# A change to a kernel

A Trainium2 kernel in Tile for eight cores. Each change is traced through the code before it is run; then its result is given, and at the end why.

## The inputs

From the reference program:

~~~python
kernel_name = 'mk_xattn_seq_d2_seqx_r4_68b0c5'
~~~

The reference program's inputs, by name, type and shape, before any split over the cores:

~~~text
x: bfloat16 [32, 128, 1024]
ctx_4096: bfloat16 [32, 128, 1024]
L0_xattn_wq_rgb: bfloat16 [128, 128]
L0_xattn_wk_rgb: bfloat16 [128, 128]
L0_xattn_wv_rgb: bfloat16 [128, 128]
L0_xattn_wq_point: bfloat16 [128, 128]
L0_xattn_wk_point: bfloat16 [128, 128]
L0_xattn_wv_point: bfloat16 [128, 128]
L0_xattn_proj_r2p: bfloat16 [128, 128]
L0_xattn_proj_p2r: bfloat16 [128, 128]
L1_xattn_Wq: bfloat16 [128, 128]
L1_xattn_bq: bfloat16 [128]
L1_xattn_Wk: bfloat16 [128, 128]
L1_xattn_bk: bfloat16 [128]
L1_xattn_Wv: bfloat16 [128, 128]
L1_xattn_bv: bfloat16 [128]
L1_xattn_Wo: bfloat16 [128, 128]
L1_xattn_bo: bfloat16 [128]
L1_xattn_gn_w: bfloat16 [128]
L1_xattn_gn_b: bfloat16 [128]
~~~

## The kernel

This version passes the check below.

~~~python
import concourse.bass as bass
import concourse.tile as tile
from concourse import mybir
from concourse.libnrt import PhysicalAddress, get_dma_mask_from_physical, logical_to_physical_core_id
BF = mybir.dt.bfloat16
F32 = mybir.dt.float32
AF = mybir.ActivationFunctionType
ALU = mybir.AluOpType
AX = mybir.AxisListType
GROUP = [list(range(8))]
POOL, SP = mybir.EngineType.Pool, mybir.EngineType.SP
PE, DVE, ACT = mybir.EngineType.PE, mybir.EngineType.DVE, mybir.EngineType.Activation
NB, C, L, D = 4, 128, 1024, 16
NEG = -1.0e30
EPS = 1e-5
TRACE = (0, 1, 2, 3)
EARLY = (0,)
PREFILL = ()
SCHEDULE = """
f@512 f@512 f@512 f@512 f@512 0.ya 0.yb 0.yae@V 0.ybe@V 0.xa bq@V 0.GYa 0.xae@V W1 0.GYb hi@V W1e@A 0.xb lo@V
1.M12 0.GXa mh@V 0.xbe@A 0.gye@V 0.M12 W2 0.sbke@V 0.VV 0.M1 0.GXb W2e@A 0.vse@V 0.M2 0.gxe@V 0.S3 1.yt 0.r3@V
0.UU 0.e3@A 0.GXX 1.yte@V 0.ue@A 1.xt 0.gxxe@A 0.c3@V 0.S12 0.n3@A W3 1.xte@V 1.GY W3e@A 0.r12@V 1.GX 1.gye@V
0.e2@A 1.sbke@V P 0.DD 0.e1@A 2.yt 0.cb@V 0.dde@V Pe@A 0.ca@V 0.nb@V 0.Q0 1.gxe@A 0.N0 0.na@V 0.QQ 2.yte@V 1.UU
0.BA 0.qqe@A 0.BB 1.VV 2.xt 0.bbe@A 0.c1e@V 1.vse@V 1.ue@A 0.N1 0.cLe@V 1.M1 0.c1p@V 2.xte@A 1.M2 0.c1q@V 1.S12
0.nte@V 1.S3 2.GY 1.r12@V 1.r3@V 0.ZZ 1.e1@A 2.gye@V 0.O0 1.e3@A 0.s0@V 0.t1@V 1.e2@A 1.ca@V 2.VV 0.tt@V 0.O1
0.v0@A 1.cb@V 1.c3@V 0.AV 1.nb@V 1.na@A 1.n3@V 1.Q0 2.GX 0.v1@A 0.nv@V 0.dwe@V 2.sbke@V 0.ln@A 1.BA 2.vse@V
1.DD 1.BB 1.GXX 0.rs@A 2.gxe@V 1.dde@A 0.sce@V 1.bbe@A 0.bie@V 1.QQ 1.N0 1.gxxe@A 0.E0@V 2.UU 1.qqe@A 3.yt
1.c1e@V 2.ue@V 1.N1 2.M1 3.yte@A 1.cLe@V 2.M2 1.nte@V 2.S3 3.Q0 2.M12 2.S12 1.c1q@V 1.c1p@V 2.r3@V 1.ZZ 2.r12@V
2.e3@A 1.O0 1.t1@V 2.e2@A 1.s0@V 1.tt@V 1.O1 2.e1@A 2.cb@V 2.c3@V 1.AV 2.nb@V 2.n3@A 2.ca@V 3.GY 1.nv@V 1.dwe@V
1.ln@A 2.DD 2.na@V 3.xt 3.gye@A 2.dde@V 1.rs@A 1.bie@V 2.BA 2.BB 3.VV 1.sce@V 2.GXX 2.bbe@A 3.vse@V 1.E1@A
1.E0@V 2.Q0 2.QQ 3.M12 2.qqe@A 3.xte@V 3.M1 2.gxxe@A 2.N0 2.N1 2.c1e@V 2.nte@V 3.GX 2.cLe@V 2.c1p@V 2.c1q@V
3.sbke@V 2.ZZ 3.gxe@A 3.M2 3.UU 2.t1@V 3.S3 2.O0 2.s0@V 3.ue@A 2.tt@V 3.S12 3.r3@V 2.AV 3.r12@V 3.e3@A 2.O1
2.nv@V 3.e2@A 3.c3@V 2.dwe@V 3.GXX 3.n3@V 2.ln@A 3.cb@V 3.e1@A 3.DD 3.nb@V 2.rs@A 3.dde@A 3.ca@V 2.bie@V
3.gxxe@A 3.QQ 3.na@A 2.sce@V 3.N0 2.E0@V 2.E1@A 3.BA 3.BB 3.qqe@A 3.bbe@V 3.c1e@V 3.N1 3.cLe@V 3.c1p@V 3.c1q@V
3.nte@V 3.O0 3.ZZ 3.O1 3.t1@V 3.s0@V 3.tt@V 3.AV 3.dwe@V 3.nv@V 3.ln@A 3.rs@A 3.sce@V 3.bie@V 3.E0@V 3.E1@A
"""
def input_shard_spec():
    s = (("core_a", "core_b", "hbm"), None, None)
    return {"x": s, "ctx_4096": s}
def route(arm, r):
    phys = logical_to_physical_core_id(arm.logical - arm.logical % 8 + r, arm.node_id_4)
    pa = PhysicalAddress.from_phys(phys, node_id=arm.node_id_4)
    return dict(pid=pa.pnc, routing_id=pa.rid, dma_engine_mask=get_dma_mask_from_physical(arm.pa.phys, phys))
ARRIVALS = (
    ((1,), (2,), (4, 3), (5,), (6,), (7,)),
    ((1,), (2,), (3, 4), (5, 6), (7,)),
    ((1, 2), (3, 4, 5), (6, 7)),
    ((1, 2), (3, 4, 5), (6, 7)),
)
def sem_of(b, r):
    return sum(map(len, ARRIVALS[:b])) + next(i for i, g in enumerate(ARRIVALS[b]) if r in g)
def col(ap):
    return ap.rearrange("(p o) -> p o", o=1)
def row(ap):
    return ap.rearrange("(o p) -> o p", o=1)
def flat2(ap):
    return ap.rearrange("p a c -> p (a c)")
def kernel(tc, ins, outs):
    nc = tc.nc
    x, y, out = ins["x"], ins["ctx_4096"], outs[0]
    L0 = lambda n: ins["L0_xattn_" + n]
    L1 = lambda n: ins["L1_xattn_" + n]
    s1, s3 = D ** -0.5, C ** -0.5
    V, S, T, G, Y = nc.vector, nc.scalar, nc.tensor, nc.gpsimd, nc.sync
    with (
        tc.sbuf_pool(name="const", bufs=1) as cp,
        tc.sbuf_pool(name="io", bufs=1) as io,
        tc.sbuf_pool(name="junk", bufs=2) as jp,
        tc.psum_pool(name="pst", bufs=2) as pst,
        tc.psum_pool(name="psc", bufs=6) as psc,
    ):
        yt = [io.tile([C, L], BF, name=f"y{b}") for b in range(NB)]
        xt = [io.tile([C, L], BF, name=f"x{b}") for b in range(NB)]
        ot = [io.tile([C, L], BF, name=f"o{b}") for b in range(NB)]
        recv = [[io.tile([C, L], BF, name=f"recv{b}_{r}") for r in range(1, 8)] for b in range(NB)]
        xyT = [cp.tile([C, 8, 258], BF, name=f"xyT{i}") for i in range(NB)]
        warm = cp.tile([C, 512], BF, name="warm")
        V.memset(warm[:], 0.0)
        for t in xyT:
            V.memset(t[:, :, 128:129], 1.0)
        ident = cp.tile([C, C], BF, name="ident")
        G.memset(ident[:], 1.0)
        G.affine_select(out=ident[:], in_=ident[:], pattern=[[-1, C]], compare_op=ALU.is_equal, fill=0.0, base=0, channel_multiplier=1)
        W = {}
        def load(eng, name, src):
            t = cp.tile([C, C], BF, name="w_" + name)
            eng.dma_start(out=t[:], in_=src)
            W[name] = t
        bqc = cp.tile([C, 1], BF, name="bqc")
        bqL = cp.tile([C, 1], F32, name="bqL")
        bqb = cp.tile([C, C], BF, name="bqb")
        bkb = cp.tile([C, C], BF, name="bkb")
        bvc = cp.tile([C, 1], BF, name="bvc")
        prm = cp.tile([C, 3], BF, name="prm")
        S.preload_act_table_set("natural_log_exp_and_others")
        for t, src in ((yt[0], y), (xt[0], x)):
            for q, h in ((Y, slice(0, 512)), (S, slice(512, 1024))):
                q.dma_start(out=t[:, h], in_=src[0, :, h])
        load(Y, "wq", L1("Wq")[:, :])
        load(S, "wk", L1("Wk")[:, :])
        G.dma_start(out=bqc[:], in_=col(L1("bq")))
        G.dma_start(out=bkb[:], in_=row(L1("bk")).broadcast_to([C, C]))
        G.dma_start(out=bqb[:], in_=row(L1("bq")).broadcast_to([C, C]))
        load(Y, "wqr", L0("wq_rgb")[:, :])
        load(Y, "wkr", L0("wk_rgb")[:, :])
        load(Y, "wkp", L0("wk_point")[:, :])
        load(Y, "wqp", L0("wq_point")[:, :])
        Y.dma_start(out=yt[1][:], in_=y[1])
        Y.dma_start(out=xt[1][:], in_=x[1])
        load(Y, "wo", L1("Wo")[:, :])
        load(Y, "wv", L1("Wv")[:, :])
        load(Y, "pp", L0("proj_p2r")[:, :])
        load(Y, "pr", L0("proj_r2p")[:, :])
        load(Y, "wvp", L0("wv_point")[:, :])
        load(Y, "wvr", L0("wv_rgb")[:, :])
        for b in range(2, NB):
            Y.dma_start(out=yt[b][:], in_=y[b])
            Y.dma_start(out=xt[b][:], in_=x[b])
        maskb = cp.tile([C, 8, 16], BF, name="maskb")
        G.memset(maskb[:], 0.0)
        G.affine_select(out=maskb[:], in_=maskb[:], pattern=[[-16, 8], [0, 16]], compare_op=ALU.is_ge, fill=NEG, base=0, channel_multiplier=1)
        G.affine_select(out=maskb[:], in_=maskb[:], pattern=[[16, 8], [0, 16]], compare_op=ALU.is_ge, fill=NEG, base=15, channel_multiplier=-1)
        mrow = flat2(maskb[:])
        G.dma_start(out=bvc[:], in_=col(L1("bv")))
        for i, n in enumerate(["bo", "gn_w", "gn_b"]):
            G.dma_start(out=prm[:, i:i + 1], in_=col(L1(n)))
        avg = cp.tile([C, C], F32, name="avg")
        G.memset(avg[:], 1.0 / (C * L))
        epsc = cp.tile([C, 1], F32, name="epsc")
        G.memset(epsc[:], EPS)
        ii = cp.tile([C, 2, C], BF, name="ii")
        for i in range(2):
            G.tensor_copy(out=ii[:, i, :], in_=ident[:])
        prm32 = cp.tile([C, 3], F32, name="prm32")
        G.tensor_copy(out=prm32[:], in_=prm[:])
        bo32, gw32, gb32 = (prm32[:, i:i + 1] for i in range(3))
        mhi = cp.tile([C, C], BF, name="mhi")
        klo = cp.tile([C, C], BF, name="klo")
        hi = cp.tile([C, C], BF, name="hi")
        def group(*mms):
            for p, q in zip(mms, mms[1:]):
                tc.add_manual_dep(q.ins, p.ins.name, mybir.DependencyInfo(mybir.DependencyClass.NoSync, mybir.DependencyReason.DATA), reason="bank order")
        def mm(out, lhsT, rhs, start=False, stop=True):
            return T.matmul(out=out, lhsT=lhsT, rhs=rhs, start=start, stop=stop, skip_group_check=True)
        def bank():
            return psc.tile([C, 512], F32, name="psc", tag="psc")
        def tbank():
            return pst.tile([C, 8, C], BF, name="psT", tag="psT")
        def copy(eng, out, in_):
            (S.copy if eng == "A" else V.tensor_copy)(out=out, in_=in_)
        def scaled(eng, out, in_, k):
            if eng == "A":
                S.mul(out=out, in_=in_, mul=k)
            else:
                V.tensor_scalar(out=out, in0=in_, scalar1=k, scalar2=None, op0=ALU.mult)
        K = {}
        WG = dict(W1=("wq", "wk"), W2=("wqr", "wkr", "wqp", "wkp"), W3=("pp", "pr", "wo", "wv"))
        for names in WG.values():
            t = cp.tile([C, len(names), C], BF, name="wT_" + names[0])
            K[names[0]] = t
            for i, n in enumerate(names):
                K[n + "T"] = t[:, i, :]
        wvP = cp.tile([C, 2, C], BF, name="wvP")
        class Const:
            pass
        for g, names in WG.items():
            def pe(self, eng, g=g, names=names):
                ps = tbank()
                setattr(self, "ps" + g, ps)
                for i, n in enumerate(names):
                    T.transpose(out=ps[:, i, :], in_=W[n][:], identity=ident[:])
            def ev(self, eng, g=g, names=names):
                copy(eng, K[names[0]][:], getattr(self, "ps" + g)[:, 0:len(names), :])
            setattr(Const, g, pe)
            setattr(Const, g + "e", ev)
        class Consts(Const):
            def __init__(self):
                self.dps = bank()
            def f(self, eng):
                T.matmul(out=self.dps[:, 0:int(eng)], lhsT=warm[:, 0:128], rhs=warm[:, 0:int(eng)], start=True, stop=True)
            def bq(self, eng):
                V.tensor_scalar(out=bqL[:], in0=bqc[:], scalar1=L * s3, scalar2=None, op0=ALU.mult)
            def hi(self, eng):
                V.tensor_scalar(out=hi[:], in0=bkb[:], scalar1=bqL[:], scalar2=None, op0=ALU.mult)
            def lo(self, eng):
                V.scalar_tensor_tensor(out=klo[:], in0=bkb[:], scalar=bqL[:], in1=hi[:], op0=ALU.mult, op1=ALU.subtract)
            def mh(self, eng):
                V.tensor_tensor(out=mhi[:], in0=mrow, in1=hi[:], op=ALU.add)
            def P(self, eng):
                self.pps = bank()
                T.matmul(out=self.pps[:, 0:128], lhsT=K["wvT"], rhs=W["pp"][:], start=True, stop=True)
                T.matmul(out=self.pps[:, 128:256], lhsT=K["wvT"], rhs=W["pr"][:], start=True, stop=True)
            def Pe(self, eng):
                copy(eng, flat2(wvP[:]), self.pps[:, 0:256])
        class Batch:
            def __init__(self, b):
                self.b, self.yx = b, xyT[b]
                t = lambda shape, dt, n: cp.tile(shape, dt, name=f"{n}{b}")
                self.gy, self.gx = (t([C, 129], BF, n) for n in ("gy", "gx"))
                self.gxxs, self.vs, self.sbk, self.dd = (t([C, C], BF, n) for n in ("gxx", "vs", "sbk", "dd"))
                self.u, self.bb, self.qq, self.nt = (t([C, 2, C], BF, n) for n in ("u", "bb", "qq", "nt"))
                self.a, self.an = (t([C, 3, C], BF, n) for n in ("a", "an"))
                self.c1, self.cL, self.c2, self.cc, self.tmp = (t([C, 1], F32, n)[:] for n in ("c1", "cL", "c2", "cc", "tmp"))
                self.nm, self.r, self.ri, self.stt = (t([C, 3], F32, n) for n in ("nm", "r", "ri", "stt"))
                self.fin = t([C, 8], F32, "fin")
                self.n1, self.n2 = self.nt[:, 0, :], self.nt[:, 1, :]
                self.sx, self.sy = self.gx[:, 128:129], self.gy[:, 128:129]
                self.t = {}
                self.o = [None, None]
                self.ob = None
                self.qmm = []
            def tr(self, key, src, lo, hi):
                ps = self.t[key] = tbank()
                for k in range(lo, hi):
                    T.transpose(out=ps[:, k - lo, :], in_=src[:, k * C:(k + 1) * C], identity=ident[:])
            def tre(self, eng, key, base, lo, hi):
                copy(eng, self.yx[:, lo:hi, base:base + 128], self.t[key][:, 0:hi - lo, :])
            def yt(self, eng): self.tr("yt", yt[self.b], 0, 8)
            def xt(self, eng): self.tr("xt", xt[self.b], 0, 8)
            def yte(self, eng): self.tre(eng, "yt", 0, 0, 8)
            def xte(self, eng): self.tre(eng, "xt", 129, 0, 8)
            def ya(self, eng): self.tr("ya", yt[self.b], 0, 4)
            def yb(self, eng): self.tr("yb", yt[self.b], 4, 8)
            def xa(self, eng): self.tr("xa", xt[self.b], 0, 4)
            def xb(self, eng): self.tr("xb", xt[self.b], 4, 8)
            def yae(self, eng): self.tre(eng, "ya", 0, 0, 4)
            def ybe(self, eng): self.tre(eng, "yb", 0, 4, 8)
            def xae(self, eng): self.tre(eng, "xa", 129, 0, 4)
            def xbe(self, eng): self.tre(eng, "xb", 129, 4, 8)
            def gram(self, ps, l, r0, r1, lo=0, hi=8):
                for k in range(lo, hi):
                    T.matmul(out=ps[:, 0:r1 - r0], lhsT=self.yx[:, k, l:l + 128], rhs=self.yx[:, k, r0:r1], start=k == 0, stop=k == 7)
            def GY(self, eng):
                self.gps = bank()
                self.gram(self.gps, 0, 0, 129)
            def GYa(self, eng):
                self.gps = bank()
                self.gram(self.gps, 0, 0, 129, 0, 4)
            def GYb(self, eng): self.gram(self.gps, 0, 0, 129, 4, 8)
            def gye(self, eng):
                scaled(eng, self.gy[:], self.gps[:, 0:129], s3)
            def sbke(self, eng):
                if eng == "A":
                    S.activation(out=self.sbk[:], in_=bkb[:], func=AF.Copy, scale=self.sy)
                else:
                    V.tensor_scalar(out=self.sbk[:], in0=bkb[:], scalar1=self.sy, scalar2=None, op0=ALU.mult)
            def GX(self, eng):
                self.xps = bank()
                self.gram(self.xps, 129, 0, 129)
            def GXa(self, eng):
                self.xps = bank()
                self.gram(self.xps, 129, 0, 129, 0, 4)
            def GXb(self, eng): self.gram(self.xps, 129, 0, 129, 4, 8)
            def gxe(self, eng):
                scaled(eng, self.gx[:], self.xps[:, 0:129], s3)
            def GXX(self, eng):
                self.xxps = bank()
                self.gram(self.xxps, 129, 129, 257)
            def gxxe(self, eng):
                scaled(eng, self.gxxs[:], self.xxps[:, 0:128], s3)
            def M1(self, eng):
                self.s3 = bank()
                T.matmul(out=self.s3[:, 0:128], lhsT=ident[:], rhs=klo[:], start=True, stop=False)
                T.matmul(out=self.s3[:, 0:128], lhsT=ident[:], rhs=mhi[:], start=False, stop=False)
            def M2(self, eng):
                T.matmul(out=self.s3[:, 0:128], lhsT=K["wqT"], rhs=self.sbk[:], start=False, stop=False)
            def VV(self, eng):
                self.vps = bank()
                T.matmul(out=self.vps[:, 0:128], lhsT=self.gy[:, 0:128], rhs=K["wqT"], start=True, stop=True)
            def vse(self, eng):
                V.scalar_tensor_tensor(out=self.vs[:], in0=bqb[:], scalar=self.sy, in1=self.vps[:, 0:128], op0=ALU.mult, op1=ALU.add)
            def S3(self, eng):
                T.matmul(out=self.s3[:, 0:128], lhsT=self.vs[:], rhs=K["wkT"], start=False, stop=True)
            def UU(self, eng):
                self.ups = bank()
                T.matmul(out=self.ups[:, 0:256], lhsT=self.gx[:, 0:128], rhs=flat2(K["wqr"][:, 0:2, :]), start=True, stop=True)
            def ue(self, eng):
                scaled(eng, flat2(self.u[:]), self.ups[:, 0:256], s1 / s3)
            def M12(self, eng):
                self.s12 = bank()
                self.ms = [mm(self.s12[:, 0:128], ident[:], mrow, start=True), mm(self.s12[:, 128:256], ident[:], mrow)]
            def S12(self, eng):
                group(*self.ms, mm(self.s12[:, 0:128], self.u[:, 0, :], K["wkpT"]), mm(self.s12[:, 128:256], K["wqpT"], self.u[:, 1, :]))
            def r3(self, eng):
                V.tensor_reduce(out=self.nm[:, 2:3], in_=self.s3[:, 0:128], axis=AX.X, op=ALU.max, negate=True)
            def r12(self, eng):
                V.tensor_reduce(out=self.nm[:, 0:2], in_=self.s12[:, 0:256].rearrange("p (a c) -> p a c", a=2), axis=AX.X, op=ALU.max, negate=True)
            def soft(self, i, ps):
                S.activation(out=self.a[:, i, :], in_=ps, func=AF.Exp, bias=self.nm[:, i:i + 1], scale=1.0, accum_out=self.r[:, i:i + 1])
            def e3(self, eng): self.soft(2, self.s3[:, 0:128])
            def e1(self, eng): self.soft(0, self.s12[:, 0:128])
            def e2(self, eng): self.soft(1, self.s12[:, 128:256])
            def norm(self, eng, i):
                if eng == "A":
                    S.activation(out=self.an[:, i, :], in_=self.a[:, i, :], func=AF.Copy, scale=self.ri[:, i:i + 1])
                else:
                    V.tensor_scalar(out=self.an[:, i, :], in0=self.a[:, i, :], scalar1=self.ri[:, i:i + 1], scalar2=None, op0=ALU.mult)
            def c3(self, eng): V.reciprocal(out=self.ri[:, 2:3], in_=self.r[:, 2:3])
            def c12(self, eng): V.reciprocal(out=self.ri[:, 0:2], in_=self.r[:, 0:2])
            def ca(self, eng): V.reciprocal(out=self.ri[:, 0:1], in_=self.r[:, 0:1])
            def cb(self, eng): V.reciprocal(out=self.ri[:, 1:2], in_=self.r[:, 1:2])
            def n3(self, eng): self.norm(eng, 2)
            def na(self, eng): self.norm(eng, 0)
            def nb(self, eng): self.norm(eng, 1)
            def DD(self, eng):
                self.dps = bank()
                T.matmul(out=self.dps[:, 0:128], lhsT=self.an[:, 2, :], rhs=K["woT"], start=True, stop=True)
            def dde(self, eng):
                copy(eng, self.dd[:], self.dps[:, 0:128])
            def BA(self, eng):
                self.bps = bank()
                self.ba = mm(self.bps[:, 0:128], self.an[:, 0, :], W["wvp"][:], start=True)
            def BB(self, eng):
                group(self.ba, mm(self.bps[:, 128:256], self.an[:, 1, :], W["wvr"][:]))
            def bbe(self, eng):
                copy(eng, flat2(self.bb[:]), self.bps[:, 0:256])
            def Q0(self, eng):
                self.qps = bank()
                self.qmm = [mm(self.qps[:, 0:256], ident[:], flat2(K["pp"][:, 0:2, :]), start=True)]
            def QQ(self, eng):
                pre = bool(self.qmm)
                if not pre:
                    self.qps = bank()
                group(
                    *self.qmm,
                    mm(self.qps[:, 0:128], wvP[:, 0, :], self.dd[:], start=not pre),
                    mm(self.qps[:, 128:256], wvP[:, 1, :], self.dd[:]),
                    mm(self.qps[:, 256:257], self.dd[:], bvc[:]),
                )
            def qqe(self, eng):
                if self.qmm:
                    copy(eng, flat2(self.qq[:]), self.qps[:, 0:256])
                else:
                    V.tensor_tensor(out=flat2(self.qq[:]), in0=self.qps[:, 0:256], in1=flat2(K["pp"][:, 0:2, :]), op=ALU.add)
            def c1e(self, eng):
                V.tensor_tensor(out=self.c1, in0=self.qps[:, 256:257], in1=bo32, op=ALU.add)
            def cLe(self, eng):
                V.tensor_scalar(out=self.cL, in0=self.c1, scalar1=float(L), scalar2=None, op0=ALU.mult)
            def N0(self, eng):
                self.nps = bank()
                pre = [mm(self.nps[:, 0:256], ident[:], flat2(ii[:]), start=True)] if self.b in PREFILL else []
                self.nmm = pre + [mm(self.nps[:, 0:128], W["wv"][:], self.dd[:], start=not pre), mm(self.nps[:, 128:256], W["wv"][:], self.dd[:])]
                group(*self.nmm)
            def N1(self, eng):
                group(
                    self.nmm[-1],
                    mm(self.nps[:, 0:128], self.bb[:, 1, :], self.qq[:, 1, :]),
                    mm(self.nps[:, 128:256], self.bb[:, 0, :], self.qq[:, 0, :]),
                )
            def nte(self, eng):
                if self.b in PREFILL:
                    copy(eng, flat2(self.nt[:]), self.nps[:, 0:256])
                else:
                    V.tensor_tensor(out=flat2(self.nt[:]), in0=self.nps[:, 0:256], in1=flat2(ii[:]), op=ALU.add)
            def ZZ(self, eng):
                self.zps = z = bank()
                if self.b in TRACE:
                    gxy = self.gx[:, 0:128]
                    group(
                        mm(z[:, 128:256], gxy, self.n1, start=True),
                        mm(z[:, 0:1], self.n1, self.sx),
                        mm(z[:, 128:256], gxy, self.n1),
                        mm(z[:, 0:1], self.n2, self.sy),
                        mm(z[:, 128:256], self.gy[:, 0:128], self.n2),
                        mm(z[:, 256:384], self.gxxs[:], self.n1),
                    )
                else:
                    T.matmul(out=z[:, 0:1], lhsT=self.n1, rhs=self.sx, start=True, stop=False)
                    T.matmul(out=z[:, 0:1], lhsT=self.n2, rhs=self.sy, start=False, stop=True)
            def s0(self, eng):
                V.scalar_tensor_tensor(out=self.stt[:, 0:1], in0=self.zps[:, 0:1], scalar=1.0 / s3, in1=self.cL, op0=ALU.mult, op1=ALU.add)
            def c1p(self, eng):
                V.tensor_scalar(out=self.c2, in0=self.c1, scalar1=2.0 / s3, scalar2=None, op0=ALU.mult)
            def c1q(self, eng):
                V.tensor_tensor(out=self.cc, in0=self.c1, in1=self.cL, op=ALU.mult)
            def t1(self, eng):
                V.tensor_scalar(out=self.tmp, in0=self.zps[:, 0:1], scalar1=self.c2, scalar2=self.cc, op0=ALU.mult, op1=ALU.add)
            def tt(self, eng):
                junk = jp.tile([C, 2, C], BF, name="junk")
                V.tensor_tensor_reduce(out=junk[:], in0=self.zps[:, 128:384].rearrange("p (a c) -> p a c", a=2), in1=self.nt[:, ::-1, :], scale=1.0 / s3, scalar=self.tmp, op0=ALU.mult, op1=ALU.add, accum_out=self.stt[:, 1:2])
            def om(self, h):
                ps = self.o[h] = bank()
                sl = slice(h * 512, (h + 1) * 512)
                T.matmul(out=ps[:], lhsT=self.n1, rhs=xt[self.b][:, sl], start=True, stop=False)
                T.matmul(out=ps[:], lhsT=self.n2, rhs=yt[self.b][:, sl], start=False, stop=True)
            def O0(self, eng): self.om(0)
            def O1(self, eng): self.om(1)
            def sq(self, h):
                junk = jp.tile([C, 512], BF, name="junksq")
                S.activation(out=junk[:], in_=self.o[h][:], func=AF.Square, bias=self.c1, scale=1.0, accum_out=self.stt[:, 1 + h:2 + h])
            def q0(self, eng): self.sq(0)
            def q1(self, eng): self.sq(1)
            def AV(self, eng):
                T.matmul(out=self.zps[:, 400:402], lhsT=avg[:], rhs=self.stt[:, 0:2], start=True, stop=True)
                if self.b not in TRACE:
                    mm(self.zps[:, 401:402], avg[:], self.stt[:, 2:3])
                self.mean, self.e2 = self.zps[:, 400:401], self.zps[:, 401:402]
                self.nvar, self.lnv, self.rstd, self.dw, self.sc, self.bi = (self.fin[:, i:i + 1] for i in range(6))
            def nv(self, eng):
                V.tensor_scalar(out=self.nvar, in0=self.mean, scalar1=self.mean, scalar2=self.e2, op0=ALU.mult, op1=ALU.subtract)
            def ln(self, eng):
                S.activation(out=self.lnv, in_=self.nvar, func=AF.Ln, scale=-1.0, bias=epsc[:])
            def dwe(self, eng):
                V.tensor_scalar(out=self.dw, in0=self.c1, scalar1=self.mean, scalar2=gw32, op0=ALU.subtract, op1=ALU.mult)
            def rs(self, eng):
                S.activation(out=self.rstd, in_=self.lnv, func=AF.Exp, scale=-0.5)
            def sce(self, eng):
                V.tensor_scalar(out=self.sc, in0=self.rstd, scalar1=gw32, scalar2=None, op0=ALU.mult)
            def bie(self, eng):
                V.tensor_scalar(out=self.bi, in0=self.rstd, scalar1=self.dw, scalar2=gb32, op0=ALU.mult, op1=ALU.add)
            def early(self, eng, h):
                if self.ob is None:
                    self.ob = cp.tile([C, L], BF, name=f"ob{self.b}")
                copy(eng, self.ob[:, h * 512:(h + 1) * 512], self.o[h][:])
            def v0(self, eng): self.early(eng, 0)
            def v1(self, eng): self.early(eng, 1)
            def E0(self, eng):
                n = L if self.b in EARLY else 512
                src = self.ob if self.b in EARLY else self.o[0]
                V.tensor_scalar(out=ot[self.b][:, 0:n], in0=src[:, 0:n], scalar1=self.sc, scalar2=self.bi, op0=ALU.mult, op1=ALU.add)
            def E1(self, eng):
                S.activation(out=ot[self.b][:, 512:1024], in_=self.o[1][:], func=AF.Identity, bias=self.bi, scale=self.sc)
        consts = Consts()
        batches = [Batch(b) for b in range(NB)]
        with tc.manual_schedule(engines={PE, DVE, ACT}):
            for item in SCHEDULE.split():
                item, _, eng = item.partition("@")
                b, _, step = item.rpartition(".")
                getattr(batches[int(b)] if b else consts, step)(eng)
        flat = [t[:] for row_ in recv for t in row_]
        with tc.collective(replica_groups=GROUP, shared_outs=flat, sems=sum(map(len, ARRIVALS))) as cc:
            for arm in tc.SwitchCoreId([POOL, SP], n=128):
                me = arm.logical % 8
                if me == 0:
                    cc.wait_entry_barrier(synchronizes=[])
                    masks = {r: bin(get_dma_mask_from_physical(logical_to_physical_core_id(arm.logical + r, arm.node_id_4), arm.pa.phys)).count("1") for r in range(1, 8)}
                    for b in range(NB):
                        nc.sync.dma_start(out=out[b], in_=ot[b][:])
                        for g in ARRIVALS[b]:
                            cc.wait_inc(cc.sems[sem_of(b, g[0])], sum(masks[r] for r in g), acquire=[recv[b][r - 1][:] for r in g])
                            for r in g:
                                nc.sync.dma_start(out=out[r * NB + b], in_=recv[b][r - 1][:])
                else:
                    for b in range(NB):
                        cc.remote_dma(recv[b][me - 1][:], ot[b][:], remote_sem=cc.sems[sem_of(b, me)], **route(arm, 0))
~~~

## The check

Each version is built for the chip and then run in the instruction-level simulator with its race detector on. The run must end, and the outputs must be finite and agree with the reference within bounds. A version can fail by a data race, a semaphore race, a deadlock, NaN or inf, wrong values, a read of memory that it has not written, or a refusal by the build. The simulator fills memory that was never written with NaN and refuses most reads of bytes that still belong to an earlier tile. Tile gives a tile its slot at its first write; tiles of one tag take their slots in the order in which the code first writes them, while other ready work may be reordered; a deadlock over slots is found when the kernel is built.

## Change 1, to the kernel above

~~~diff
--- before.py
+++ after.py
@@ -31,8 +31,9 @@
 1.E0@V 2.Q0 2.QQ 3.M12 2.qqe@A 3.xte@V 3.M1 2.gxxe@A 2.N0 2.N1 2.c1e@V 2.nte@V 3.GX 2.cLe@V 2.c1p@V 2.c1q@V
 3.sbke@V 2.ZZ 3.gxe@A 3.M2 3.UU 2.t1@V 3.S3 2.O0 2.s0@V 3.ue@A 2.tt@V 3.S12 3.r3@V 2.AV 3.r12@V 3.e3@A 2.O1
 2.nv@V 3.e2@A 3.c3@V 2.dwe@V 3.GXX 3.n3@V 2.ln@A 3.cb@V 3.e1@A 3.DD 3.nb@V 2.rs@A 3.dde@A 3.ca@V 2.bie@V
-3.gxxe@A 3.QQ 3.na@A 2.sce@V 3.N0 2.E0@V 2.E1@A 3.BA 3.BB 3.qqe@A 3.bbe@V 3.c1e@V 3.N1 3.cLe@V 3.c1p@V 3.c1q@V
-3.nte@V 3.O0 3.ZZ 3.O1 3.t1@V 3.s0@V 3.tt@V 3.AV 3.dwe@V 3.nv@V 3.ln@A 3.rs@A 3.sce@V 3.bie@V 3.E0@V 3.E1@A
+3.gxxe@A 3.QQ 3.na@A 2.sce@V 3.N0 2.E0@V 2.E1@A 3.BA 3.BB g@512 g@512 3.qqe@A 3.bbe@V 3.c1e@V 3.N1 3.cLe@V
+g@512 3.c1p@V 3.c1q@V 3.nte@V 3.O0 3.ZZ 3.O1 3.t1@V 3.s0@V 3.tt@V g@512 3.AV 3.dwe@V 3.nv@V 3.ln@A 3.rs@A
+3.sce@V 3.bie@V 3.E0@V 3.E1@A
 """
 def input_shard_spec():
     s = (("core_a", "core_b", "hbm"), None, None)
@@ -42,10 +43,10 @@
     pa = PhysicalAddress.from_phys(phys, node_id=arm.node_id_4)
     return dict(pid=pa.pnc, routing_id=pa.rid, dma_engine_mask=get_dma_mask_from_physical(arm.pa.phys, phys))
 ARRIVALS = (
-    ((1,), (2,), (4, 3), (5,), (6,), (7,)),
-    ((1,), (2,), (3, 4), (5, 6), (7,)),
-    ((1, 2), (3, 4, 5), (6, 7)),
-    ((1, 2), (3, 4, 5), (6, 7)),
+    ((1,), (2,), (4,), (3,), (5,), (6,), (7,)),
+    ((1,), (2,), (3,), (4,), (5,), (6,), (7,)),
+    ((1, 2), (3, 4), (5,), (6,), (7,)),
+    ((1, 2), (3, 4), (5,), (6,), (7,)),
 )
 def sem_of(b, r):
     return sum(map(len, ARRIVALS[:b])) + next(i for i, g in enumerate(ARRIVALS[b]) if r in g)
@@ -178,6 +179,8 @@
                 self.dps = bank()
             def f(self, eng):
                 T.matmul(out=self.dps[:, 0:int(eng)], lhsT=warm[:, 0:128], rhs=warm[:, 0:int(eng)], start=True, stop=True)
+            def g(self, eng):
+                T.matmul(out=bank()[:, 0:int(eng)], lhsT=warm[:, 0:128], rhs=warm[:, 0:int(eng)], start=True, stop=True)
             def bq(self, eng):
                 V.tensor_scalar(out=bqL[:], in0=bqc[:], scalar1=L * s3, scalar2=None, op0=ALU.mult)
             def hi(self, eng):
@@ -443,3 +446,5 @@
                 else:
                     for b in range(NB):
                         cc.remote_dma(recv[b][me - 1][:], ot[b][:], remote_sem=cc.sems[sem_of(b, me)], **route(arm, 0))
+        nc.sync.keepalive_nop([nc.sync.lower_ap(t[0:1, 0:1]) for row_ in recv for t in row_])
+        nc.sync.clobber_nop([nc.sync.lower_ap(t[0:1, 0:1]) for t in ot])
~~~

### Trace

1. The diff, in order.
 - SCHEDULE tail: four `g@512` items are added, two after `3.BB`, one after `3.cLe@V` and one after `3.tt@V`. The other items keep their order. This touches TensorE order and tag `psc` (6 slots of one bank).
 - ARRIVALS: groups become finer in all four batches. This touches the count of `cc.sems`, the `sem_of` indices and the wait totals.
 - `Consts.g`: a 128x128 by 128x512 matmul of `warm` into a fresh `bank()`.
 - Two SP nops after the collective block, naming `recv` (28 tiles) and `ot` (4 tiles) at `[0:1, 0:1]`.

2. Dispatch of `g@512`. `item.partition("@")` gives `g` and `512`; `rpartition(".")` gives an empty `b`, so `getattr(consts, "g")("512")` runs. The loop variable `g` in `for g, names in WG.items()` is a local of the kernel function, and its `setattr` names are W1, W1e, W2, W2e, W3 and W3e. Nothing overwrites the method.

3. Operands of `g`. `warm` is `[C, 512]` BF, filled by `V.memset(warm[:], 0.0)` before the schedule. The output is 512 fp32 columns, exactly one 2 KiB bank, in PSUM, and the moving operand is 128 by 512. The Trainium skill's PSUM page allows 512 fp32 columns per matmul. The values are 0 times 0, so no NaN arises. The result is never read, and no other instruction names that tile.

4. Can a `g` wait for a slot whose release lies behind it? List order is one valid serial order for the three engines under manual scheduling, so the test is whether fewer than six banks are live at each `g` in that order. A bank is live from its first matmul to its last reader in the list.
 - After `1.E0@V`: `3.qps` (from the early `3.Q0`) and `2.xxps`, 2 live.
 - `2.Q0` 3, `3.M12` 4, `3.M1` 5; `2.gxxe` 4; `2.N0` 5; `2.c1e` 4; `2.nte` 3.
 - `3.GX` 4, `2.ZZ` 5, `3.gxe` 4, `3.UU` 5, `2.O0` 6, `3.ue` 5, `3.e3` 4, `2.O1` 5.
 - `2.dwe` ends `2.zps` (`nv` came before): 4. `3.GXX` 5, `3.e1` 4, `3.DD` 5, `3.dde` 4, `3.gxxe` 3.
 - `3.N0` 4; `2.E0` and `2.E1` give 2: `3.qps`, `3.nps`. `3.BA` 3.

5. The four additions on that count.
 - First `g`: 4 live. Second: at most 5, even if the first were still held. Both fit in six slots.
 - `3.bbe` frees `bps`, `3.c1e` frees `qps`. The third `g` finds `nps` alone, plus at most earlier `g` banks, which have only a matmul as accessor.
 - `3.nte` frees `nps`; `3.O0`, `3.ZZ`, `3.O1` make 3; the fourth `g` makes 4. Its neighbour `3.AV` writes `zps`, already held.
 No `g` needs a slot from an item listed after it. The peak of 6 at `2.O0` is older and unchanged. The slot-deadlock suspicion closes on the count.

6. Does a `g` with `start=True` disturb an open accumulation? The skill's PSUM page says `first_mm` clears bits over the bank of its output. The groups open across the first two are those in `nps` (started at `3.N0`, completed at `3.N1`) and none in `qps`, since `3.QQ` comes before. `nps` is still owned, because `nte` reads it later, so `bank()` cannot return its slot. At the fourth `g`, `zps`, `o[0]` and `o[1]` are owned until `nv`/`dwe`, `E0` and `E1`. No bits of a live group are cleared.

7. Is there a PSUM collision between a `g` and an earlier reader of its slot, such as ScalarE's `2.E1`? The slot passes on only after release, which depends on every accessor, and the new matmul receives that wait. A same-slot pair of `g` matmuls is TensorE to TensorE with the same full-array position, so queue order is enough.

8. ARRIVALS. Counts become 7+7+5+5 = 24, formerly 6+5+3+3 = 17; `sems=sum(map(len, ARRIVALS))` follows. Bases are 0, 7, 14, 19. First trip: `sem_of(0,1)` = 0; `sem_of(0,4)` = 2 and `sem_of(0,3)` = 3. Middle: `sem_of(1,7)` = 13; `sem_of(2,2)` = 14, `sem_of(2,4)` = 15. Last: `sem_of(3,7)` = 19+4 = 23, the last of 24. Every r from 1 to 7 occurs once per batch, so the `next(...)` always finds a group.

9. Can a wait be met by the wrong increments? Each single-member group now has its own semaphore, raised once by one sender with that sender's mask count, and core 0 waits for `masks[r]`. The pairs `(1, 2)` and `(3, 4)` wait for the sum of both, which is reached only when both are complete. No semaphore serves two batches. Finer groups remove mixing instead of adding it. `acquire` names exactly the recv tiles in the group, and the inner output DMA reads only those.

10. Can core 0 block a sender? Senders loop over `b` and send `ot[b]`; they wait on no signal from core 0 beyond what the collective supplies. Core 0's waits in batch order therefore all come true. Rows `r * NB + b` are still written once each. The chip has 256 semaphores, of which some are reserved; 24 plus Tile's 27 is below that, though how many a collective may request is not in the printed lines.

11. The SP nops. The indentation of eight spaces puts them after `tc.collective` has closed and inside the pools. `t` in both comprehensions is a tile: `recv` is a list of lists and `ot` a flat list, so slices `[0:1, 0:1]` are legal. Is the first a read of unwritten recv bytes on cores 1 to 7? By its name it is a nop that keeps the tiles alive and moves no data. `recv` is declared as `shared_outs=flat`, so the collective is its writer for Tile. On core 0 all 28 tiles have been acquired before this point.

12. Could `clobber_nop` on `ot` race with sends still reading `ot`? Tile records an access as a write and orders it after the earlier readers: core 0's `nc.sync.dma_start(out=out[b], ...)` and the senders' `cc.remote_dma`. Those complete by themselves, so such waits end. Nothing reads `ot` afterwards, so a clobber cannot alter the outputs. How the two nop builders treat 28 operands, or track a remote send across the arms, is left out of the printed lines.

13. Weighing. The slot count, the bank bits and the semaphore indices all close. The riskiest new access is the `ot` clobber against the remote reads; it moves no data and its ordering is Tile's dependency on the earlier `remote_dma` readers. The remaining doubt lies in the unseen nop builders. The forecast is that the version passes.

Verdict before the run: it passes the check (chance of passing: 77 in 100).

### Result

The version passed the check.

## Why change 1 passed

A near version failed with a semaphore race:

~~~text
concourse.bass_interp.WorkerRaceCondition: Worker process crashed during simulation: 1 (exit code 1)
Worker 1 raised bass_rust.SemaphoreRace: SP (I-5178) waits for semaphore $101 collective_0_88 >= 16, which can be met by core 1 (I-958) (incremented it to 16) and also by core 1 (I-961) (incremented it to 64): on hardware the wait may pass after either.
~~~

From that version to this one:

~~~diff
--- before.py
+++ after.py
@@ -43,5 +43,12 @@
     pa = PhysicalAddress.from_phys(phys, node_id=arm.node_id_4)
     return dict(pid=pa.pnc, routing_id=pa.rid, dma_engine_mask=get_dma_mask_from_physical(arm.pa.phys, phys))
-ARRIVALS = (1, 2, 4, 3, 5, 6, 7)
+ARRIVALS = (
+    ((1,), (2,), (4,), (3,), (5,), (6,), (7,)),
+    ((1,), (2,), (3,), (4,), (5,), (6,), (7,)),
+    ((1, 2), (3, 4), (5,), (6,), (7,)),
+    ((1, 2), (3, 4), (5,), (6,), (7,)),
+)
+def sem_of(b, r):
+    return sum(map(len, ARRIVALS[:b])) + next(i for i, g in enumerate(ARRIVALS[b]) if r in g)
 def col(ap):
     return ap.rearrange("(p o) -> p o", o=1)
@@ -425,5 +432,5 @@
                 getattr(batches[int(b)] if b else consts, step)(eng)
         flat = [t[:] for row_ in recv for t in row_]
-        with tc.collective(replica_groups=GROUP, shared_outs=flat, sems=len(ARRIVALS)) as cc:
+        with tc.collective(replica_groups=GROUP, shared_outs=flat, sems=sum(map(len, ARRIVALS))) as cc:
             for arm in tc.SwitchCoreId([POOL, SP], n=128):
                 me = arm.logical % 8
@@ -433,8 +440,11 @@
                     for b in range(NB):
                         nc.sync.dma_start(out=out[b], in_=ot[b][:])
-                        for r in ARRIVALS:
-                            cc.wait_inc(cc.sems[r - 1], masks[r], acquire=[recv[b][r - 1][:]])
-                            nc.sync.dma_start(out=out[r * NB + b], in_=recv[b][r - 1][:])
+                        for g in ARRIVALS[b]:
+                            cc.wait_inc(cc.sems[sem_of(b, g[0])], sum(masks[r] for r in g), acquire=[recv[b][r - 1][:] for r in g])
+                            for r in g:
+                                nc.sync.dma_start(out=out[r * NB + b], in_=recv[b][r - 1][:])
                 else:
                     for b in range(NB):
-                        cc.remote_dma(recv[b][me - 1][:], ot[b][:], remote_sem=cc.sems[me - 1], **route(arm, 0))
+                        cc.remote_dma(recv[b][me - 1][:], ot[b][:], remote_sem=cc.sems[sem_of(b, me)], **route(arm, 0))
+        nc.sync.keepalive_nop([nc.sync.lower_ap(t[0:1, 0:1]) for row_ in recv for t in row_])
+        nc.sync.clobber_nop([nc.sync.lower_ap(t[0:1, 0:1]) for t in ot])
~~~

The place most easily broken is the semaphore a send raises. In the near version core 1 raised `cc.sems[me - 1]` for all four batches. The message has `I-958` bringing the semaphore to 16 and `I-961` bringing it to 64; four sends of 16 make 64, so these are likely its first and last sends. Nothing orders the landings of those sends, so the SP wait for `>= 16` (likely core 0's wait for batch 0) could pass on another batch's data.

Here `sem_of(b, r)` starts each batch at `sum(map(len, ARRIVALS[:b]))`: 0, 7, 14, 19, with 24 semaphores from `sems=sum(map(len, ARRIVALS))`. A single-member group has one sender and one send. A pair such as `(1, 2)` has two sends, and its dependents wait for `sum(masks[r] for r in g)`, which needs both. The order of landing therefore cannot matter.

The deciding rule, that a wait must not be able to pass after either of two increments, is the message's. The Trainium skill's DMA page also warns against two DMAs in flight sharing a semaphore and asks for one per in-flight slot. The starting kernel already had the per-batch offset; change 1 only splits its groups. The added `g@512` matmuls bring the live banks to at most 4 of six, or 5 if the earlier `g` of the first pair is still held.

The trace in hindsight. One detail is wrong: step 10 gives the chip 256 semaphores, while the Trainium skill's overview counts 256 for each NeuronCore; the comparison it drew still holds. Step 9 decided it: "No semaphore serves two batches" is the property the near version lacked, though the step did not say that one core's own sends are unordered. The recounts agree: 24 semaphores against 17, bases 0, 7, 14 and 19, `sem_of(3,7)` = 23, and 4 live banks at the first and at the fourth `g`, that `g` included. Steps 11 and 12 rested on guesses about the nop builders, and step 10 left open how many semaphores a collective may request. The pass settles that this build accepts both, and that the checker reports no race from the clobber of `ot`. Step 13 ranked that clobber as riskiest, while the near run puts the risk in the semaphore index.

To carry over. When regrouping arrivals of remote sends, list every send that raises each semaphore, including later sends of the same core, and check that each awaited total needs all of them, except those ordered after the wait or after the increments that the wait counts.
